# Filler matmuls on the tensor engine through the last pipeline trip and the final token scatter

A Trainium2 kernel in raw Bass, reviewed for correctness before it was run.

## The reference

~~~python
import numpy as np
import jax
import jax.numpy as jnp
def _softmax(x, axis=-1):
    return jax.nn.softmax(x, axis=axis)
def _gelu(x):
    return jax.nn.gelu(x, approximate=True)
def _silu(x):
    return jax.nn.silu(x)
def _sigmoid(x):
    return jax.nn.sigmoid(x)
def _layernorm(x, axis=-1, eps=1e-05):
    m = jnp.mean(x, axis=axis, keepdims=True)
    v = jnp.var(x, axis=axis, keepdims=True)
    return (x - m) / jnp.sqrt(v + eps)
def _scatter_add(tgt, idx, src, axis=0):
    return tgt.at[idx].add(src)
def _segment_sum(src, seg, n):
    return jax.ops.segment_sum(src, seg, n)
kernel_name = 'mk_decoder_postln_d1_seqx_r8_9555d8'
def setup_inputs(seed: int=0):
    np.random.seed(seed)
    _w = jnp.asarray
    def _rec_inputs():
        import jax
        import jax.numpy as jnp
        _rk = jax.random.key(seed)
        x = -0.000125 + 0.9999 * jax.random.normal(jax.random.fold_in(_rk, 1), (4, 256, 256), jnp.float32)
        _lenS = 256 - jax.random.randint(jax.random.fold_in(_rk, 7), (4,), 0, max(1, 256 // 4) + 1, jnp.int32)
        _lenS2 = 64 - jax.random.randint(jax.random.fold_in(_rk, 8), (4,), 0, max(1, 64 // 4) + 1, jnp.int32)
        _ctx_2048P = jax.random.normal(jax.random.fold_in(_rk, 11), (4, 16, 256), jnp.float32)
        _ctx_2048c = jax.random.dirichlet(jax.random.fold_in(_rk, 511), 0.3 * jnp.ones((16,), jnp.float32), (4, 64))
        _ctx_2048t = jnp.einsum('bsk,bkd->bsd', _ctx_2048c, _ctx_2048P)
        _ctx_2048t = _ctx_2048t * jax.lax.rsqrt(jnp.mean(jnp.square(_ctx_2048t)) + 1e-12) * 0.953939
        ctx_2048 = -0.000514642 + 1.00011 * (_ctx_2048t + 0.3 * jax.random.normal(jax.random.fold_in(_rk, 611), (4, 64, 256), jnp.float32))
        _validS = jnp.arange(256)[None, :] < _lenS[:, None]
        _validS2 = jnp.arange(64)[None, :] < _lenS2[:, None]
        _causal = jnp.tril(jnp.ones((256, 256), dtype=bool))
        mask_BxS2_bk0 = jnp.logical_not(jnp.broadcast_to(_validS2[:, :], (4, 64)))
        return (x, ctx_2048, mask_BxS2_bk0)
    x, ctx_2048, mask_BxS2_bk0 = _rec_inputs()
    def _L0_attn_setup():
        import jax, jax.numpy as jnp
        import numpy as np
        HIDDEN = 256
        N_HEADS = 16
        HEAD_DIM = HIDDEN // N_HEADS
        def rotate_half(x):
            x1, x2 = jnp.split(x, 2, axis=-1)
            return jnp.concatenate([-x2, x1], axis=-1)
        key = jax.random.key(seed)
        k0, k1, k2, k3, k4 = jax.random.split(key, 5)
        B, S = (1, 256)
        scale = 1.0 / np.sqrt(HIDDEN)
        return {'hidden_states': jax.random.normal(k0, (B, S, HIDDEN), dtype=jnp.float32), 'Wq': jax.random.normal(k1, (HIDDEN, HIDDEN), dtype=jnp.float32) * scale, 'Wk': jax.random.normal(k2, (HIDDEN, HIDDEN), dtype=jnp.float32) * scale, 'Wv': jax.random.normal(k3, (HIDDEN, HIDDEN), dtype=jnp.float32) * scale, 'Wo': jax.random.normal(k4, (HIDDEN, HIDDEN), dtype=jnp.float32) * scale, 'gate': jnp.zeros((1, N_HEADS, 1, 1), dtype=jnp.float32)}
    _L0_attn_all = _L0_attn_setup()
    _L0_attn_in = {k: v for k, v in _L0_attn_all.items() if k in ('Wq', 'Wk', 'Wv', 'Wo', 'gate')}
    del _L0_attn_all
    def _L0_xattn_setup():
        import jax, jax.numpy as jnp
        import numpy as np
        H = 256
        NH = 16
        HD = H // NH
        EPS = 1e-06
        def rmsnorm(x, w, eps=EPS):
            var = jnp.mean(x * x, axis=-1, keepdims=True)
            return x * jax.lax.rsqrt(var + eps) * w
        key = jax.random.key(seed)
        ks = jax.random.split(key, 9)
        B, L, M = (4, 512, 32)
        s = 1.0 / np.sqrt(H)
        return {'hidden_states': jax.random.normal(ks[0], (B, L, H), dtype=jnp.float32), 'memory_tokens': jax.random.normal(ks[1], (B, M, H), dtype=jnp.float32), 'memory_mask': jax.random.randint(ks[2], (B, M), 0, 2).astype(bool), 'norm_w': jnp.ones((H,), dtype=jnp.float32), 'wq': jax.random.normal(ks[3], (H, H), dtype=jnp.float32) * s, 'wk': jax.random.normal(ks[4], (H, H), dtype=jnp.float32) * s, 'wv': jax.random.normal(ks[5], (H, H), dtype=jnp.float32) * s, 'wo': jax.random.normal(ks[6], (H, H), dtype=jnp.float32) * s, 'wg': jax.random.normal(ks[7], (H, H), dtype=jnp.float32) * s}
    _L0_xattn_all = _L0_xattn_setup()
    _L0_xattn_in = {k: v for k, v in _L0_xattn_all.items() if k in ('norm_w', 'wq', 'wk', 'wv', 'wo', 'wg')}
    del _L0_xattn_all
    def _L0_ffn_setup():
        import jax, jax.numpy as jnp
        import numpy as np
        E = 64
        K = 8
        H = 256
        I = 96
        CAP = 64
        def _moe(hidden_states, gate_w, wg, wu, wd):
            B, S, Hd = hidden_states.shape
            x = hidden_states.reshape(-1, Hd)
            T = x.shape[0]
            logits = x @ gate_w.T
            probs = jax.nn.softmax(logits.astype(jnp.float32), axis=-1)
            w, sel = jax.lax.top_k(probs, K)
            w = w / jnp.sum(w, axis=-1, keepdims=True)
            w = w.astype(x.dtype)
            eid = sel.reshape(-1)
            tok = jnp.repeat(jnp.arange(T), K)
            oh = jax.nn.one_hot(eid, E, dtype=jnp.int32)
            pos = jnp.sum(jnp.cumsum(oh, axis=0) * oh, axis=-1) - 1
            valid = pos < CAP
            slot = jnp.where(valid, pos, CAP)
            xin = jnp.zeros((E, CAP + 1, Hd), x.dtype).at[eid, slot].set(x[tok])
            inp = xin[:, :CAP]
            h = jax.nn.silu(jnp.einsum('ech,ehi->eci', inp, wg)) * jnp.einsum('ech,ehi->eci', inp, wu)
            out = jnp.einsum('eci,eih->ech', h, wd)
            out_pad = jnp.concatenate([out, jnp.zeros((E, 1, Hd), out.dtype)], axis=1)
            g = out_pad[eid, slot] * (w.reshape(-1) * valid.astype(w.dtype))[:, None]
            y = jnp.zeros((T, Hd), x.dtype).at[tok].add(g)
            return y.reshape(B, S, Hd)
        key = jax.random.key(seed)
        k1, k2, k3, k4, k5 = jax.random.split(key, 5)
        hidden_states = jax.random.normal(k1, (1, 256, H), dtype=jnp.float32)
        gate_w = jax.random.normal(k2, (E, H), dtype=jnp.float32) * 0.02
        wg = jax.random.normal(k3, (E, H, I), dtype=jnp.float32) * 0.02
        wu = jax.random.normal(k4, (E, H, I), dtype=jnp.float32) * 0.02
        wd = jax.random.normal(k5, (E, I, H), dtype=jnp.float32) * 0.02
        return {'hidden_states': hidden_states, 'gate_w': gate_w, 'wg': wg, 'wu': wu, 'wd': wd}
    _L0_ffn_all = _L0_ffn_setup()
    _L0_ffn_in = {k: v for k, v in _L0_ffn_all.items() if k in ('gate_w', 'wg', 'wu', 'wd')}
    del _L0_ffn_all
    return {'x': x, 'ctx_2048': ctx_2048, 'mask_BxS2_bk0': mask_BxS2_bk0, 'L0_attn_Wq': _L0_attn_in['Wq'], 'L0_attn_Wk': _L0_attn_in['Wk'], 'L0_attn_Wv': _L0_attn_in['Wv'], 'L0_attn_Wo': _L0_attn_in['Wo'], 'L0_attn_gate': _L0_attn_in['gate'], 'L0_xattn_norm_w': _L0_xattn_in['norm_w'], 'L0_xattn_wq': _L0_xattn_in['wq'], 'L0_xattn_wk': _L0_xattn_in['wk'], 'L0_xattn_wv': _L0_xattn_in['wv'], 'L0_xattn_wo': _L0_xattn_in['wo'], 'L0_xattn_wg': _L0_xattn_in['wg'], 'L0_ffn_gate_w': _L0_ffn_in['gate_w'], 'L0_ffn_wg': _L0_ffn_in['wg'], 'L0_ffn_wu': _L0_ffn_in['wu'], 'L0_ffn_wd': _L0_ffn_in['wd']}
def reference(x, ctx_2048, mask_BxS2_bk0, L0_attn_Wq, L0_attn_Wk, L0_attn_Wv, L0_attn_Wo, L0_attn_gate, L0_xattn_norm_w, L0_xattn_wq, L0_xattn_wk, L0_xattn_wv, L0_xattn_wo, L0_xattn_wg, L0_ffn_gate_w, L0_ffn_wg, L0_ffn_wu, L0_ffn_wd):
    import jax
    import jax.numpy as jnp
    def _L0_attn_ref(hidden_states, Wq, Wk, Wv, Wo, gate):
        import jax, jax.numpy as jnp
        import numpy as np
        HIDDEN = 256
        N_HEADS = 16
        HEAD_DIM = HIDDEN // N_HEADS
        def rotate_half(x):
            x1, x2 = jnp.split(x, 2, axis=-1)
            return jnp.concatenate([-x2, x1], axis=-1)
        B, S, H = hidden_states.shape
        q = hidden_states @ Wq.T
        k = hidden_states @ Wk.T
        v = hidden_states @ Wv.T
        inv_freq = 1.0 / 10000.0 ** (jnp.arange(0, H, 2, dtype=jnp.float32) / H)
        t = jnp.arange(S, dtype=jnp.float32)
        freqs = t[:, None] * inv_freq[None, :]
        emb = jnp.concatenate([freqs, freqs], axis=-1)[None]
        cos, sin = (jnp.cos(emb), jnp.sin(emb))
        q = q * cos + rotate_half(q) * sin
        k = k * cos + rotate_half(k) * sin
        def split_heads(x):
            return x.reshape(B, S, N_HEADS, HEAD_DIM).transpose(0, 2, 1, 3)
        q, k, v = (split_heads(q), split_heads(k), split_heads(v))
        k_feat = jax.nn.elu(k) + 1.0
        memory = jnp.einsum('bhsd,bhse->bhde', k_feat, v)
        norm_term = k_feat.sum(axis=2)
        q_feat = jax.nn.elu(q) + 1.0
        mem_out = jnp.einsum('bhsd,bhde->bhse', q_feat, memory)
        denom = jnp.einsum('bhsd,bhd->bhs', q_feat, norm_term)[..., None]
        mem_out = mem_out / denom
        scale = 1.0 / jnp.sqrt(jnp.float32(HEAD_DIM))
        scores = jnp.einsum('bhqd,bhkd->bhqk', q, k) * scale
        attn = jnp.einsum('bhqk,bhkd->bhqd', jax.nn.softmax(scores, axis=-1), v)
        g = jax.nn.sigmoid(gate)
        combined = g * mem_out + (1.0 - g) * attn
        combined = combined.transpose(0, 2, 1, 3).reshape(B, S, H)
        return combined @ Wo.T
    def _L0_xattn_ref(hidden_states, memory_tokens, memory_mask, norm_w, wq, wk, wv, wo, wg):
        import jax, jax.numpy as jnp
        import numpy as np
        H = 256
        NH = 16
        HD = H // NH
        EPS = 1e-06
        def rmsnorm(x, w, eps=EPS):
            var = jnp.mean(x * x, axis=-1, keepdims=True)
            return x * jax.lax.rsqrt(var + eps) * w
        B, L, C = hidden_states.shape
        M = memory_tokens.shape[1]
        scale = HD ** (-0.5)
        x = rmsnorm(hidden_states, norm_w)
        q = (x @ wq.T).reshape(B, L, NH, HD)
        k = (memory_tokens @ wk.T).reshape(B, M, NH, HD)
        v = (memory_tokens @ wv.T).reshape(B, M, NH, HD)
        attn = jnp.einsum('blhd,bmhd->bhlm', q, k) * scale
        attn = jnp.where(memory_mask[:, None, None, :], attn, -jnp.inf)
        attn = jax.nn.softmax(attn, axis=-1)
        attn = jnp.nan_to_num(attn, nan=0.0)
        out = jnp.einsum('bhlm,bmhd->blhd', attn, v).reshape(B, L, C)
        out = out @ wo.T
        gate = jax.nn.sigmoid(x @ wg.T)
        return gate * out
    def _L0_ffn_ref(hidden_states, gate_w, wg, wu, wd):
        import jax, jax.numpy as jnp
        import numpy as np
        E = 64
        K = 8
        H = 256
        I = 96
        CAP = 64
        def _moe(hidden_states, gate_w, wg, wu, wd):
            B, S, Hd = hidden_states.shape
            x = hidden_states.reshape(-1, Hd)
            T = x.shape[0]
            logits = x @ gate_w.T
            probs = jax.nn.softmax(logits.astype(jnp.float32), axis=-1)
            w, sel = jax.lax.top_k(probs, K)
            w = w / jnp.sum(w, axis=-1, keepdims=True)
            w = w.astype(x.dtype)
            eid = sel.reshape(-1)
            tok = jnp.repeat(jnp.arange(T), K)
            oh = jax.nn.one_hot(eid, E, dtype=jnp.int32)
            pos = jnp.sum(jnp.cumsum(oh, axis=0) * oh, axis=-1) - 1
            valid = pos < CAP
            slot = jnp.where(valid, pos, CAP)
            xin = jnp.zeros((E, CAP + 1, Hd), x.dtype).at[eid, slot].set(x[tok])
            inp = xin[:, :CAP]
            h = jax.nn.silu(jnp.einsum('ech,ehi->eci', inp, wg)) * jnp.einsum('ech,ehi->eci', inp, wu)
            out = jnp.einsum('eci,eih->ech', h, wd)
            out_pad = jnp.concatenate([out, jnp.zeros((E, 1, Hd), out.dtype)], axis=1)
            g = out_pad[eid, slot] * (w.reshape(-1) * valid.astype(w.dtype))[:, None]
            y = jnp.zeros((T, Hd), x.dtype).at[tok].add(g)
            return y.reshape(B, S, Hd)
        return _moe(hidden_states, gate_w, wg, wu, wd)
    x = _layernorm(x + _L0_attn_ref(x, L0_attn_Wq, L0_attn_Wk, L0_attn_Wv, L0_attn_Wo, L0_attn_gate), axis=-1)
    x = _layernorm(x + _L0_xattn_ref(x, ctx_2048, mask_BxS2_bk0, L0_xattn_norm_w, L0_xattn_wq, L0_xattn_wk, L0_xattn_wv, L0_xattn_wo, L0_xattn_wg), axis=-1)
    x = _layernorm(x + _L0_ffn_ref(x, L0_ffn_gate_w, L0_ffn_wg, L0_ffn_wu, L0_ffn_wd), axis=-1)
    return x
_drawn_inputs = setup_inputs
def setup_inputs(seed=0):
    import zlib
    import numpy as np
    out = dict(_drawn_inputs(seed))
    spreads = {'L0_attn_gate': (0.0, 0.8), 'L0_xattn_norm_w': (1.0, 0.2)}
    factors = {'L0_ffn_gate_w': 8.0, 'L0_ffn_wg': 8.0, 'L0_ffn_wu': 8.0, 'L0_ffn_wd': 8.0}
    for name, (base, spread) in spreads.items():
        noise = np.random.default_rng([zlib.crc32(name.encode()), seed]).standard_normal(out[name].shape)
        drawn = base * np.exp(spread * noise) if base else spread * noise
        out[name] = jnp.asarray(drawn.astype(out[name].dtype))
    for name, factor in factors.items():
        out[name] = (out[name] * factor).astype(out[name].dtype)
    return out
~~~

## The kernel before

This version passed the check below.

Parts that the change does not touch are left out, as marked.

~~~python
from contextlib import ExitStack
import concourse.bass as bass
from concourse import mybir
import numpy as np
ALU = mybir.AluOpType
ACT = mybir.ActivationFunctionType
F32 = mybir.dt.float32
BF16 = mybir.dt.bfloat16
I32 = mybir.dt.int32
U8 = mybir.dt.uint8
AX = mybir.AxisListType
B, T, D = 4, 256, 256
P = 128
NT, NC = T // P, D // P
NH, HD = 16, 16
HC = NH // NC
HV = HD + 1
VW = 32
HG = P // VW
MEM = 64
E, TOPK, INNER, CAP = 64, 8, 96, 64
PAIRS = E // 2
RING = 8
LATE = 11
LATE_GRP = 4
GU_W, WD_W = 2 * 2 * NC * INNER, 2 * D
ROW = D + E + 1
NTOK = B * T
TILES = NTOK // P
ROWS = NTOK + CAP
SLOTS = E * CAP
GRING = 10
YRING = 6
CHAINS = 3
NEG = -1.0e30
GROUPS_Q = ((0, 3), (0, 2), (0, 1))
GROUPS_K = ((0, 1), (0, 1), (0, 1), (1, 2), (1, 2), (2, 3))
SPLIT_ROWS = 6 * HD
GRP = 8
W_NAMES = ("q", "k", "v", "o", "xq", "xg", "xo", "xk", "xv")
CONST = {}
# ... lines 42 to 47 left out
CONST_W = _at
PARAM_W = NH + NC
def build(nc, x_tok, x_feat, weights, router, params, ctx_feat, mask_row, mask_col, consts,
          wgu, wd, out):
    with ExitStack() as ctx:
        def sb(name, shape, dt=F32):
            return ctx.enter_context(nc.sbuf_tensor(name, shape, dt))
        def ps(name, shape, dt=F32):
            return ctx.enter_context(nc.psum_tensor(name, shape, dt))
# ... lines 57 to 130 left out
        eprob = sb("eprob", [P, NT, E])
        top = sb("top", [P, NT, TOPK])
        tsum = sb("tsum", [P, NT])
        left = sb("left", [P, NT, E])
        wrow = sb("wrow", [P, NT, E])
        keycol = sb("keycol", [P, NT])
        later = sb("later", [P, P], BF16)
        ones_sq = sb("ones_sq", [P, P], BF16)
        sel = sb("sel", [P, NT, E], BF16)
        sel_sum = sb("sel_sum", [P, NT, E], BF16)
        valid = sb("valid", [P, NT, E])
        place_val = sb("place_val", [P, NT, E])
        eight = sb("eight", [P, NT, TOPK])
        idx_slot = sb("idx_slot", [P, NT, TOPK], I32)
        idx_out = sb("idx_out", [P, PAIRS], I32)
        zeros = sb("zeros", [P, ROW])
# ... lines 147 to 175 left out
        ACCS = 2 * CHAINS
# ... lines 177 to 182 left out
        SA = ps("SA", [P, 1024])
        SB = ps("SB", [P, 1024])
        O = ps("O", [P, 2, 512])
        M = ps("M", [P, 2, 512])
        slot = (SA, SB)
        def gate_place(a):
            return O[:, 0, :] if a is not None else SA[:, 0:512]
        def context_place(a, t):
            return M if a is not None or t == 0 else O
        part_d = nc.dram_tensor("part_d", [B, 2, 3, P, NC, T], BF16, kind="Internal").ap()
        xin_d = nc.dram_tensor("xin_d", [SLOTS, ROW], F32, kind="Internal").ap()
        acc_d = [nc.dram_tensor(f"acc_d{c}", [2 * ROWS, D], F32, kind="Internal").ap() for c in range(CHAINS)]
        PER = dict(
# ... lines 196 to 202 left out
            x2=2, x2_mm=1, x2_ev=1, lg_mm=1, lmax=1, lbias=1, eprob=2, top=2, tsum=1,
            trec=1, left=2, wraw=1, wrow=2, sel=1, sel_sum=1, pos_mm=1, pval=3, eight=2, idx_slot=1, keycol=2,
            row_out=16, slotted=16 * NT * TOPK,
        )
        S = {n: ctx.enter_context(nc.semaphore(n)) for n in PER}
        for n in ("consts", "wqk_in", "wv_in", "w_in", "par_in", "ctx_in", "gates", "setup", "zeroed", "first_key", "vzero",
# ... lines 209 to 212 left out
            S[n] = ctx.enter_context(nc.semaphore(n))
        S["gu"] = [ctx.enter_context(nc.semaphore(f"gu_in{r}")) for r in range(RING)]
        S["gath"] = [ctx.enter_context(nc.semaphore(f"gathered{r}")) for r in range(GRING)]
        S["late"] = [ctx.enter_context(nc.semaphore(f"late_in{r}")) for r in range(-(-LATE // LATE_GRP))]
        S["scat"] = [ctx.enter_context(nc.semaphore(f"scatter{c}")) for c in range(CHAINS)]
        SEEDED = dict(
# ... lines 219 to 221 left out
        BASE = {n: 1 for names in SEEDED.values() for n in names}
# ... lines 223 to 249 left out
        def _(sp):
# ... lines 251 to 260 left out
            def iteration(a, b, c):
# ... lines 262 to 264 left out
                if c is not None:
# ... lines 266 to 282 left out
                    if a is None:
                        sp.wait_ge(S["zeroed"], 2)
                        sp.dma_start(xin_d.rearrange("(p s) r -> s p r", s=P),
                                     zeros[:].unsqueeze(1).broadcast_to([P, PAIRS, ROW])).then_inc(S["zero_out"], 16)
                        for n in range(CHAINS):
                            sp.dma_start(acc_d[n].rearrange("(p r) d -> p r d", p=P),
                                         zeros[:, 0:D].unsqueeze(1).broadcast_to([P, 2 * ROWS // P, D])
                                         ).then_inc(S["zero_out"], 16)
                if a is not None and b is None:
# ... lines 292 to 305 left out
            def load_rows(p):
                sp.dma_start(gath(p), xin_d[p * P:(p + 1) * P]).then_inc(S["gath"][p % GRING], 16)
            need(sp, "slotted", B - 1)
            for p in range(GRING):
                load_rows(p)
# ... lines 311 to 332 left out
        def _(pool):
# ... lines 334 to 339 left out
            nc.gpsimd.memset(ones_row[:], 1.0).then_inc(S["setup"], 1)
            nc.gpsimd.memset(ones_sq[:], 1.0).then_inc(S["setup"], 1)
            nc.gpsimd.memset(sel_sum[:], 0.0).then_inc(S["setup"], 1)
            nc.gpsimd.memset(mean_of[:], 1.0 / D).then_inc(S["setup"], 1)
# ... lines 344 to 365 left out
            def into_slots(b):
                if b == 0:
                    pool.wait_ge(S["zero_out"], 16 * (1 + CHAINS))
                need(pool, "idx_slot", b)
                need(pool, "wrow", b)
                need(pool, "x2", b)
                need(pool, "keycol", b, 1)
                for t in range(NT):
                    for k in range(TOPK):
                        nc.gpsimd.indirect_dma_start(
                            xin_d, bass.IndirectOffsetOnAxis(ap=idx_slot[:, t, k:k + 1], axis=0), row[:, t, :], None,
                            bounds_check=SLOTS - 1, oob_is_err=False).then_inc(S["slotted"], 16)
            def iteration(a, b, c):
                if b is not None:
# ... lines 380 to 383 left out
                    for n in range(NC):
                        nc.gpsimd.tensor_tensor(
                            xk_blk[:, n], xk_f[:, n, bass.ds(b, 1), :].broadcast_to([P, HC, MEM]),
                            con[:, CONST["xhead_of_row"]].unsqueeze(2).broadcast_to([P, HC, MEM]), ALU.mult
                        ).then_inc(S["kblk"], 1)
                    if b >= 1:
# ... lines 390 to 416 left out
        def _(act):
# ... lines 418 to 424 left out
            def setup():
                act.wait_ge(S["xk_mm"], 1)
                nc.scalar.activation(xk_f[:].rearrange("p c b m -> p (c b m)"), M[:, 0, :], ACT.Copy).then_inc(S["xk_ev"], 1)
                nc.scalar.activation(k_op[SPLIT_ROWS:P],
                                     con[SPLIT_ROWS:P, CONST["place_of_row"]].unsqueeze(2).broadcast_to([32, NH, T]),
                                     ACT.Copy).then_inc(S["k_rows"], 1)
                nc.scalar.activation(identb[:], ident, ACT.Copy).then_inc(S["k_rows"], 1)
                nc.scalar.activation(later[:], con[:, CONST["later"]], ACT.Copy).then_inc(S["k_rows"], 1)
            def iteration(a, b, c):
# ... lines 434 to 483 left out
                if a is not None:
                    need(act, "nmax_mm", a)
                    for i in range(2):
                        nc.scalar.activation(q_op[SPLIT_ROWS:P, 4 * i:4 * i + 4],
                                             SB[0:32, 0:512].bitcast(BF16)[:, 0:T].unsqueeze(1).broadcast_to([32, 4, T]),
                                             ACT.Copy).then_inc(S["nmax_rows"], 1)
                    exp_group(0)
# ... lines 491 to 534 left out
                if a is not None:
                    need(act, "mixed_mm", a)
                    nc.scalar.activation(mixed_f[:].rearrange("p c t -> p (c t)"), SB[:, 0:512], ACT.Copy).then_inc(S["mixed_ev"], 1)
                if b is not None:
                    router_exp()
# ... lines 540 to 567 left out
        def _(dve):
# ... lines 569 to 571 left out
            def setup():
# ... lines 573 to 579 left out
                nc.vector.tensor_copy(maskf[:], maskc[:]).then_inc(S["maskf"], 1)
                nc.vector.tensor_scalar(mbias[:], maskr[:].unsqueeze(2).broadcast_to([1, B, HC, MEM]), -1.0, -NEG,
                                        ALU.add, ALU.mult).then_inc(S["mbias"], 1)
                dve.wait_ge(S["maskf"], 1)
                nc.vector.tensor_copy(xv_m[:, :, :, HD:HV], maskf[:].unsqueeze(2).unsqueeze(3).broadcast_to([P, B, NH, 1])
                                      ).then_inc(S["xv_ev"], 1)
                for b in range(B):
                    if b % 2 == 0:
                        dve.wait_ge(S["xv_mm"], b // 2 + 1)
                    nc.vector.tensor_scalar(xv_m[:, b, :, 0:HD],
                                            SB[:, b * D:(b + 1) * D].rearrange("p (h d) -> p h d", h=NH),
                                            maskf[:, b:b + 1], None, ALU.mult).then_inc(S["xv_ev"], 1)
                dve.wait_ge(S["xv_ev"], 1 + B)
# ... lines 593 to 597 left out
            def folded():
# ... lines 599 to 606 left out
                for i, w in enumerate(("xq", "xg")):
                    nc.vector.tensor_tensor(w_sb[w][:], w_sb[w][:], M[:, 1, i * D:(i + 1) * D].unsqueeze(1).broadcast_to([P, NC, D]),
                                            ALU.subtract).then_inc(S["fold"], 1)
                nc.vector.tensor_tensor(router_sb[:], router_sb[:], M[:, 0, 0:E].unsqueeze(1).broadcast_to([P, NC, E]),
                                        ALU.subtract).then_inc(S["fold"], 1)
            def statistics(b, ln):
# ... lines 613 to 625 left out
            def scores_less_max(a, b, t):
# ... lines 627 to 629 left out
                need(dve, "xmax", b, t + 1)
                nc.vector.tensor_tensor(xp[:, t], sc, xmax[:, t].unsqueeze(2).broadcast_to([P, NH, MEM]),
                                        ALU.subtract).then_inc(S["xsub"], 1)
            def iteration(a, b, c):
# ... lines 634 to 638 left out
                def rotate():
# ... lines 640 to 642 left out
                    nc.vector.tensor_tensor(rot_a[:].rearrange("p a c t -> p (a c) t"), src,
                                            cos.unsqueeze(1).broadcast_to([P, 2 * NC, T]), ALU.mult).then_inc(S["rot"], 1)
                    nc.vector.tensor_tensor(rot_b[:].rearrange("p a c t -> p (a c) t"), src,
                                            sin.unsqueeze(1).broadcast_to([P, 2 * NC, T]), ALU.mult).then_inc(S["rot"], 1)
                    need(dve, "rot", c)
                    prev(dve, "low", c)
# ... lines 649 to 659 left out
                def memory_heads():
                    need(dve, "mem_mm", c)
                    nc.vector.tensor_tensor(
                        memory[:].rearrange("p c (h v) -> p c h v", v=HV),
                        O[:, 0, 0:NC * HC * HV].rearrange("p (c h v) -> p c h v", c=NC, h=HC),
                        con[:, CONST["head_of_row"]].unsqueeze(1).unsqueeze(3).broadcast_to([P, NC, HC, HV]), ALU.mult
                    ).then_inc(S["memory"], 1)
                def memory_out():
# ... lines 668 to 670 left out
                    need(dve, "r_lin", a, 1)
                    nc.vector.tensor_tensor(r_lin[:], r_lin[:], gate_mem[:].unsqueeze(1).broadcast_to([P, NT, NH]),
                                            ALU.mult).then_inc(S["r_lin"], 1)
                    need(dve, "r_lin", a)
                    nc.vector.tensor_tensor(mix_a[:], lin[:, :, :, 0:HD], r_lin[:].unsqueeze(3).broadcast_to([P, NT, NH, HD]),
                                            ALU.mult).then_inc(S["mix"], 1)
                def context_out():
# ... lines 678 to 683 left out
                    nc.vector.tensor_tensor(xatt[:].rearrange("p t (h d) -> p t h d", h=NH), xo[:, :, :, 0:HD],
                                            rsum[:].unsqueeze(3).broadcast_to([P, NT, NH, HD]), ALU.mult).then_inc(S["xatt"], 1)
                def second_norm():
                    need(dve, "xo_mm", b)
# ... lines 688 to 694 left out
                def rows():
                    prev(dve, "row_out", b)
                    if b >= 1:
                        need(dve, "slotted", b - 1)
                    dve.wait_ge(S["first_key"], 1)
                    nc.vector.tensor_copy(row[:, :, D + E], keycol[:]).then_inc(S["keycol"], 1)
# ... lines 701 to 731 left out
                def slots():
# ... lines 733 to 737 left out
                    nc.vector.scalar_tensor_tensor(place_val[:], pos.rearrange("p (t e) -> p t e", t=NT), -1.0,
                                                   con[:, CONST["base_slot"]].unsqueeze(1).broadcast_to([P, NT, E]),
                                                   ALU.mult, ALU.add).then_inc(S["pval"], 1)
                    need(dve, "pval", b, 2)
# ... lines 742 to 745 left out
                    need(dve, "eight", b)
                    nc.vector.tensor_scalar(idx_slot[:], eight[:], -1.0, float(SLOTS), ALU.mult, ALU.add).then_inc(S["idx_slot"], 1)
                    nc.vector.tensor_tensor(sel_sum[:], sel_sum[:], sel[:], ALU.add).then_inc(S["sel_sum"], 1)
                def mix():
# ... lines 750 to 752 left out
                    need(dve, "r_att", a, 1)
                    nc.vector.tensor_tensor(r_att[:], r_att[:], gate_att[:].unsqueeze(1).broadcast_to([P, NT, NH]),
                                            ALU.mult).then_inc(S["r_att"], 1)
                    need(dve, "r_att", a)
                    nc.vector.tensor_tensor(mix_b[:], att[:, :, :, 0:HD], r_att[:].unsqueeze(3).broadcast_to([P, NT, NH, HD]),
                                            ALU.mult).then_inc(S["mix"], 1)
                    need(dve, "mix", a)
# ... lines 760 to 771 left out
                if a is not None:
# ... lines 773 to 781 left out
                    for i in range(2, 4):
                        nc.vector.tensor_copy(q_op[SPLIT_ROWS:P, 4 * i:4 * i + 4],
                                              SB[0:32, 512:1024].bitcast(BF16)[:, 0:T].unsqueeze(1).broadcast_to([32, 4, T])
                                              ).then_inc(S["nmax_rows2"], 1)
                if b is not None:
# ... lines 787 to 802 left out
                if a is not None:
                    need(dve, "o_mm", a)
                    need(dve, "xt_in", a)
                    nc.vector.tensor_tensor(res[:].rearrange("p t d -> p (t d)"), SB[:, 512:1024],
                                            xt[:].rearrange("p t d -> p (t d)"), ALU.add).then_inc(S["res1"], 1)
                    statistics(a, 1)
# ... lines 809 to 868 left out
                if i >= 2:
                    row_shift(i - 2)
        @block.tensor
        def _(pe):
            seed(pe, SEEDED["tensor"])
            def mm(o, l, r, start=True, stop=True):
                return nc.tensor.matmul(o, l, r, start=start, stop=stop)
            def setup():
                pe.wait_ge(S["ctx_in"], 48)
                pe.wait_ge(S["w_in"], 16 * 7)
                project_ctx = [(o, c) for o in range(NC) for c in range(NC)]
                for o, c in project_ctx:
                    i = mm(M[:, 0, o * 256:(o + 1) * 256], w_sb["xk"][:, c, o * P:(o + 1) * P], ctx_sb[:, c, :, 0, :],
                           c == 0, c == NC - 1)
                i.then_inc(S["xk_mm"], 1)
                for b in range(B):
                    for c in range(NC):
                        i = mm(SB[:, b * D:(b + 1) * D], ctx_sb[:, c, b], w_sb["xv"][:, c], c == 0, c == NC - 1)
                    if b % 2:
                        i.then_inc(S["xv_mm"], 1)
            def folded():
                pe.wait_ge(S["setup"], 6)
                pe.wait_ge(S["w_in"], 16 * 7)
                pe.wait_ge(S["xk_ev"], 1)
                for c in range(NC):
                    mm(M[:, 0, 0:E], mean_of[:], router_sb[:, c], c == 0, c == NC - 1)
                pe.wait_ge(S["fold"], 2 * NC)
                for i, w in enumerate(("xq", "xg")):
                    for c in range(NC):
                        m = mm(M[:, 1, i * D:(i + 1) * D], mean_of[:], w_sb[w][:, c], c == 0, c == NC - 1)
                m.then_inc(S["fold_mm"], 1)
            def project(dst, wname, src):
                for o in range(NC):
                    for c in range(NC):
                        i = mm(dst[:, o * T:(o + 1) * T], w_sb[wname][:, c, o * P:(o + 1) * P], src[:, c, :], c == 0, c == NC - 1)
                return i
            def project_tok(dst, wname, src):
                for t in range(NT):
                    for c in range(NC):
                        i = mm(dst[:, t * D:(t + 1) * D], src[:, c, t * P:(t + 1) * P], w_sb[wname][:, c], c == 0, c == NC - 1)
                return i
            def turn(dst, src):
                for t in range(NT):
                    for c in range(NC):
                        i = nc.tensor.transpose(dst[:, c * T + t * P:c * T + (t + 1) * P], src[:, t, c * P:(c + 1) * P], ident)
                return i
            def iteration(a, b, c):
                def first(g):
                    if g == 0:
                        need(pe, "op_in", a)
                        prev(pe, "mix", a)
                    if g == 1:
                        prev(pe, "res1", a)
                        if b is None:
                            pe.wait_ge(S["xv_ev"], 1 + B)
                    if g >= 2:
                        need(pe, "s1_max", a, g - 1)
                    for n in range(2 * NT):
                        j, t = 2 * g + n // NT, n % NT
                        i = mm(slot[g % 2][:, n * T:(n + 1) * T], q_op[0:SPLIT_ROWS, j, t * P:(t + 1) * P],
                               k_op[0:SPLIT_ROWS, j, :])
                    i.then_inc(S["s1_mm"], 1)
                def maxima_turned():
                    need(pe, "nmax_lo", a)
                    if b is None:
                        pe.wait_ge(S["k_rows"], 2)
                    for n in range(2):
                        for t in range(NT):
                            i = nc.tensor.transpose(SB[0:32, n * 512:(n + 1) * 512].bitcast(BF16)[:, t * P:(t + 1) * P],
                                                    nmax_parts[:, t].rearrange("p s h -> p (s h)"), identb[:])
                    i.then_inc(S["nmax_mm"], 1)
                def second(g):
                    if g < 2:
                        need(pe, "s1_max", a)
                    else:
                        need(pe, "s2_exp", a, g - 1)
                    if g == 0:
                        need(pe, "nmax_rows", a, 1)
                    elif g == 1:
                        need(pe, "nmax_rows", a)
                        need(pe, "nmax_rows2", a)
                    for i in range(2):
                        j = place_of(2 * g + i)
                        for k in range(NT):
                            n = i * NT + k
                            m = mm(slot[g % 2][:, n * T:(n + 1) * T], k_op[:, j, k * P:(k + 1) * P], q_op[:, j, :])
                    m.then_inc(S["s2_mm"], 1)
                def weighted(g):
                    if g == 0:
                        need(pe, "mix", a, 1)
                        if c is not None:
                            need(pe, "rot", c)
                    need(pe, "s2_exp", a, g + 1)
                    for k in range(NT):
                        for i in range(2):
                            h = 2 * g + i
                            r, q = h % HG, h // HG
                            m = mm(O[r * VW:(r + 1) * VW, q // 2, (q % 2) * T:(q % 2 + 1) * T], vaug[:, k, h, :],
                                   probs[:, g % 2, i, k, :], k == 0, k == NT - 1)
                    m.then_inc(S["av_mm"], 1)
                def attention_turned(half):
                    need(pe, "att_ev", a, half + 1)
                    for t in range(NT):
                        for n in (2 * half, 2 * half + 1):
                            i = nc.tensor.transpose(SA[:, t * 512 + n * P:t * 512 + (n + 1) * P], att_f[:, n, t * P:(t + 1) * P], ident)
                    return i
                def queries():
                    need(pe, "xf_in", c)
                    if a is not None:
                        need(pe, "mix", a, 1)
                    if b is not None:
                        need(pe, "gate_th", b)
                    project(O[:, 0, :], "q", xf)
                def keys_of_self():
                    project(O[:, 1, :], "k", xf).then_inc(S["qk_mm"], 1)
                def values():
                    if a is None:
                        need(pe, "rot", c)
                        pe.wait_ge(S["wv_in"], 16)
                    project_tok(O[:, 0, :], "v", xf).then_inc(S["v_mm"], 1)
                def key_features():
                    need(pe, "feat", c)
                    if a is not None:
                        need(pe, "att_ev", a)
                    if a is None:
                        pe.wait_ge(S["consts"], 16)
                    for t in range(NT):
                        for n in range(NC):
                            i = nc.tensor.transpose(O[:, 1, t * D + n * P:t * D + (n + 1) * P], feat[:, 1, n, t * P:(t + 1) * P], ident)
                    i.then_inc(S["kfeat_mm"], 1)
                def memory_products():
                    need(pe, "v_ev", c)
                    need(pe, "kfeat_ev", c)
                    for n in range(NC):
                        for t in range(NT):
                            i = mm(O[:, 0, n * HC * HV:(n + 1) * HC * HV], kfeat_tok[:, t, n * P:(n + 1) * P],
                                   vaug[:, t, n * HC:(n + 1) * HC, 0:HV], t == 0, t == NT - 1)
                    i.then_inc(S["mem_mm"], 1)
                def memory_read():
                    need(pe, "memory", c)
                    for t in range(NT):
                        for n in range(NC):
                            i = mm(O[:, t, n * HC * HV:(n + 1) * HC * HV], feat[:, 0, n, t * P:(t + 1) * P], memory[:, n])
                    i.then_inc(S["lin_mm"], 1)
                def context_scores(t):
                    need(pe, "kblk", b)
                    if t == 0:
                        need(pe, "xq_ev", b)
                    elif a is not None:
                        need(pe, "xsub", b, t)
                    dst = context_place(a, t)
                    for n in range(NC):
                        mm(dst[:, n, :], xq_f[:, n, t * P:(t + 1) * P], xk_blk[:, n], True, False)
                        i = mm(dst[:, n, :], ones_row[:], mbias[:, bass.ds(b, 1)].rearrange("o b h m -> o (b h m)"), False, True)
                    i.then_inc(S["x_mm"], 1)
                def context_turned(t):
                    need(pe, "xexp", b, t + 1)
                    dst = context_place(a, t)
                    if a is None:
                        need(pe, "xsub", b, t + 1)
                    elif t == 0:
                        need(pe, "xsub", b)
                    else:
                        need(pe, "xpt_ev", b, t)
                    for j in range(NH // 2):
                        i = nc.tensor.transpose(dst[:, j // 4, (j % 4) * P:(j % 4 + 1) * P],
                                                xp[:, t, 2 * j:2 * j + 2, :].rearrange("p h m -> p (h m)"), ident)
                    i.then_inc(S["xpt_mm"], 1)
                def context_weighted(t):
                    need(pe, "xpt_ev", b)
                    for j in range(NH // 2):
                        i = mm(M[:, t, 2 * j * HV:(2 * j + 2) * HV], xp_t[:, t, j, :],
                               xv_blk[:, bass.ds(b, 1), j].rearrange("p b e v -> p (b e v)"))
                    i.then_inc(S["xav_mm"], 1)
                def context_out(step):
                    if step == 0:
                        need(pe, "xatt", b)
                        turn(M[:, 0, :], xatt).then_inc(S["xatt_mm"], 1)
                    else:
                        need(pe, "xatt_ev", b)
                        project_tok(M[:, 1, :], "xo", xatt_f).then_inc(S["xo_mm"], 1)
                def router_rows():
                    need(pe, "res2", b)
                    turn(M[:, 0, :], res).then_inc(S["x2_mm"], 1)
                def router_scores():
                    need(pe, "x2_ev", b)
                    for t in range(NT):
                        for n in range(NC):
                            i = mm(M[:, 1, t * E:(t + 1) * E], x2_f[:, n, t * P:(t + 1) * P], router_sb[:, n], n == 0, n == NC - 1)
                    i.then_inc(S["lg_mm"], 1)
                def slot_counts():
                    need(pe, "sel", b)
                    prev(pe, "sel_sum", b)
                    pe.wait_ge(S["k_rows"], 3)
                    for t in range(NT):
                        dst = M[:, 1, 256 + t * E:256 + (t + 1) * E]
                        mm(dst, later[:], sel[:, t], True, False)
                        if t == 1:
                            mm(dst, ones_sq[:], sel[:, 0], False, False)
                        mm(dst, ones_sq[:], sel_sum[:, 0], False, False)
                        i = mm(dst, ones_sq[:], sel_sum[:, 1], False, True)
                    i.then_inc(S["pos_mm"], 1)
                if a is not None:
                    first(0)
                    first(1)
                    first(2)
                if b is not None:
                    pe.wait_ge(S["setup"], 6)
                    pe.wait_ge(S["xk_ev"], 1)
                    pe.wait_ge(S["mbias"], 1)
                    pe.wait_ge(S["xv_blk"], 2)
                    pe.wait_ge(S["fold"], 2 * NC + 3)
                    need(pe, "res1", b)
                    prev(pe, "eprob", b)
                    prev(pe, "pval", b)
                    turn(M[:, 0, :], res).then_inc(S["x1_mm"], 1)
                if a is not None:
                    first(3)
                    first(4)
                if b is not None:
                    need(pe, "x1_ev", b)
                    project(M[:, 1, :], "xq", x1_f).then_inc(S["xq_mm"], 1)
                if a is not None:
                    first(5)
                    first(6)
                if b is not None:
                    context_scores(0)
                if c is not None and b is None:
                    queries()
                if a is not None:
                    first(7)
                if b is not None:
                    if a is not None:
                        need(pe, "mix", a, 1)
                    if a is None:
                        context_scores(1)
                    project_tok(gate_place(a), "xg", x1_f).then_inc(S["gate_mm"], 1)
                if a is not None:
                    if b is not None:
                        context_scores(1)
                    maxima_turned()
                if c is not None and b is not None:
                    queries()
                if a is not None:
                    second(0)
                    second(1)
                if c is not None:
                    keys_of_self()
                if a is not None:
                    second(2)
                if b is not None:
                    context_turned(0)
                    context_turned(1)
                if a is not None:
                    weighted(0)
                if b is not None:
                    context_weighted(0)
                if a is not None:
                    weighted(1)
                if a is not None:
                    second(3)
                if b is not None:
                    context_weighted(1)
                if a is not None:
                    weighted(2)
                    second(4)
                    weighted(3)
                    second(5)
                if b is not None:
                    context_out(0)
                if a is not None:
                    weighted(4)
                if b is not None:
                    context_out(1)
                if a is not None:
                    second(6)
                    weighted(5)
                    second(7)
                    weighted(6)
                    attention_turned(0)
                    weighted(7)
                    attention_turned(1).then_inc(S["att_mm"], 1)
                if b is not None:
                    router_rows()
                if c is not None and a is None:
                    values()
                if c is not None:
                    key_features()
                if b is not None:
                    router_scores()
                if a is not None:
                    need(pe, "mixed", a)
                    turn(SB[:, 0:512], mixed).then_inc(S["mixed_mm"], 1)
                    if c is not None:
                        values()
                    need(pe, "mixed_ev", a)
                    project_tok(SB[:, 512:1024], "o", mixed_f).then_inc(S["o_mm"], 1)
                if b is not None:
                    slot_counts()
                if c is not None:
                    memory_products()
                if c is not None and a is None:
                    setup()
                if c is not None:
                    memory_read()
                if a is None and b is None:
                    folded()
            pe.wait_ge(S["wqk_in"], 32)
            pipelined(pe, iteration)
            for i in range(PAIRS + 3):
                if i < PAIRS:
                    pe.wait_ge(S["gath"][i % GRING], 16 * (i // GRING + 1))
                    if i >= 2:
                        pe.wait_ge(S["xin"], i - 1)
                    for c in range(NC):
                        m = nc.tensor.transpose(O[:, i % 2, c * P:(c + 1) * P], gath(i)[:, c * P:(c + 1) * P], ident)
                    m.then_inc(S["gt_mm"], 1)
                if 1 <= i <= PAIRS:
                    p = i - 1
                    pe.wait_ge(S["xin"], p + 1)
                    pe.wait_ge(*loaded(p))
                    if p >= 2:
                        pe.wait_ge(S["hid"], 2 * (p - 1))
                    for e in range(2):
                        h = slice(e * CAP, (e + 1) * CAP)
                        for c in range(NC):
                            m = mm(M[h, p % 2, 0:2 * INNER], xin[:, p % 2, c, h],
                                   place(p)[0][:, e, c].rearrange("p u i -> p (u i)"), c == 0, c == NC - 1)
                    m.then_inc(S["gu_mm"], 1)
                if 2 <= i <= PAIRS + 1:
                    p = i - 2
                    pe.wait_ge(S["hid"], 2 * (p + 1))
                    if p >= 2:
                        pe.wait_ge(S["hid_ev"], p - 1)
                    nc.tensor.transpose(slot[p % 2][0:INNER, 512:512 + P], hid[:, p % 2, :], ident).then_inc(S["hid_mm"], 1)
                if i >= 3:
                    p = i - 3
                    pe.wait_ge(S["hid_ev"], p + 1)
                    if p >= 2:
                        pe.wait_ge(S["yw"], p - 1)
                    for e in range(2):
                        h = slice(e * CAP, (e + 1) * CAP)
                        m = mm(slot[p % 2][h, 0:D], hid_f[:, p % 2, h], place(p)[1][:, e])
                    m.then_inc(S["wd_mm"], 1)
def place_of(h):
    return (h % HC) * NC + h // HC
_IN = ["x_tok", "x_feat", "weights", "router", "params", "ctx_feat", "mask_row", "mask_col", "consts",
       "wgu", "wd"]
def lay_out(i):
    f = np.float32
    x = np.asarray(i["x"])
    x = np.concatenate([x, np.zeros_like(x[:1])])
    a = {"x_tok": x.reshape(B + 1, NT, P, D).transpose(0, 2, 1, 3),
         "x_feat": x.transpose(0, 2, 1).reshape(B + 1, NC, P, T).transpose(0, 2, 1, 3)}
    perm = np.arange(D).reshape(NC, HC, HD).transpose(0, 2, 1).ravel()
    ws = {"q": np.asarray(i["L0_attn_Wq"])[perm].T, "k": np.asarray(i["L0_attn_Wk"])[perm].T,
# ... lines 1225 to 1228 left out
    a["router"] = np.asarray(i["L0_ffn_gate_w"]).T.reshape(NC, P, E).transpose(1, 0, 2)
    gate = np.broadcast_to(np.asarray(i["L0_attn_gate"]).reshape(1, NH), (P, NH))
    a["params"] = np.concatenate([gate, np.asarray(i["L0_xattn_norm_w"]).reshape(NC, P).T], 1)
    c = np.asarray(i["ctx_2048"]).transpose(2, 0, 1).reshape(NC, P, B, 1, MEM).transpose(1, 0, 2, 3, 4)
    a["ctx_feat"] = np.broadcast_to(c, (P, NC, B, 2, MEM))
    m = np.asarray(i["mask_BxS2_bk0"])
    a["mask_row"] = m[None]
# ... lines 1236 to 1255 left out
def kernel(**inputs):
# ... lines 1257 to 1260 left out
    args = [nc.dram_tensor(n, a.shape, mybir.dt.from_np(a.dtype), kind="ExternalInput").ap() for n, a in arrays.items()]
    out = nc.dram_tensor("out", (NTOK // P, P, D), F32, kind="ExternalOutput").ap()
# ... lines 1263 to 1266 left out
~~~

## The change

The change keeps the PE array busy while the last batch runs alone through cross-attention, the router and slotting, and while its token rows are scattered, so that the expert phase begins at the warm clock. `spare_products(n)` issues 512-column bf16 matmuls of `ones_sq` into `SB[:, 0:512]`, which that trip does not otherwise use. `last_chain` places a tuned number of them before each long wait, only when `a is None`. After the pipeline, four more follow each completed scatter, paced by the `slotted` count.

~~~diff
--- before.py
+++ after.py
@@ -911,9 +911,15 @@
                 for t in range(NT):
                     for c in range(NC):
                         i = nc.tensor.transpose(dst[:, c * T + t * P:c * T + (t + 1) * P], src[:, t, c * P:(c + 1) * P], ident)
                 return i
+            def spare_products(n):
+                for _ in range(n):
+                    mm(SB[:, 0:512], ones_sq[:], ones_sq[:].unsqueeze(1).broadcast_to([P, 4, P]))
             def iteration(a, b, c):
+                def last_chain(n):
+                    if a is None:
+                        spare_products(n)
                 def first(g):
                     if g == 0:
                         need(pe, "op_in", a)
                         prev(pe, "mix", a)
@@ -1012,8 +1018,9 @@
                     i.then_inc(S["lin_mm"], 1)
                 def context_scores(t):
                     need(pe, "kblk", b)
                     if t == 0:
+                        last_chain(3)
                         need(pe, "xq_ev", b)
                     elif a is not None:
                         need(pe, "xsub", b, t)
                     dst = context_place(a, t)
@@ -1021,8 +1028,9 @@
                         mm(dst[:, n, :], xq_f[:, n, t * P:(t + 1) * P], xk_blk[:, n], True, False)
                         i = mm(dst[:, n, :], ones_row[:], mbias[:, bass.ds(b, 1)].rearrange("o b h m -> o (b h m)"), False, True)
                     i.then_inc(S["x_mm"], 1)
                 def context_turned(t):
+                    last_chain((8, 1)[t])
                     need(pe, "xexp", b, t + 1)
                     dst = context_place(a, t)
                     if a is None:
                         need(pe, "xsub", b, t + 1)
@@ -1034,30 +1042,36 @@
                         i = nc.tensor.transpose(dst[:, j // 4, (j % 4) * P:(j % 4 + 1) * P],
                                                 xp[:, t, 2 * j:2 * j + 2, :].rearrange("p h m -> p (h m)"), ident)
                     i.then_inc(S["xpt_mm"], 1)
                 def context_weighted(t):
+                    last_chain((4, 0)[t])
                     need(pe, "xpt_ev", b)
                     for j in range(NH // 2):
                         i = mm(M[:, t, 2 * j * HV:(2 * j + 2) * HV], xp_t[:, t, j, :],
                                xv_blk[:, bass.ds(b, 1), j].rearrange("p b e v -> p (b e v)"))
                     i.then_inc(S["xav_mm"], 1)
                 def context_out(step):
                     if step == 0:
+                        last_chain(5)
                         need(pe, "xatt", b)
                         turn(M[:, 0, :], xatt).then_inc(S["xatt_mm"], 1)
                     else:
+                        last_chain(2)
                         need(pe, "xatt_ev", b)
                         project_tok(M[:, 1, :], "xo", xatt_f).then_inc(S["xo_mm"], 1)
                 def router_rows():
+                    last_chain(6)
                     need(pe, "res2", b)
                     turn(M[:, 0, :], res).then_inc(S["x2_mm"], 1)
                 def router_scores():
+                    last_chain(2)
                     need(pe, "x2_ev", b)
                     for t in range(NT):
                         for n in range(NC):
                             i = mm(M[:, 1, t * E:(t + 1) * E], x2_f[:, n, t * P:(t + 1) * P], router_sb[:, n], n == 0, n == NC - 1)
                     i.then_inc(S["lg_mm"], 1)
                 def slot_counts():
+                    last_chain(11)
                     need(pe, "sel", b)
                     prev(pe, "sel_sum", b)
                     pe.wait_ge(S["k_rows"], 3)
                     for t in range(NT):
@@ -1077,16 +1091,18 @@
                     pe.wait_ge(S["xk_ev"], 1)
                     pe.wait_ge(S["mbias"], 1)
                     pe.wait_ge(S["xv_blk"], 2)
                     pe.wait_ge(S["fold"], 2 * NC + 3)
+                    last_chain(10)
                     need(pe, "res1", b)
                     prev(pe, "eprob", b)
                     prev(pe, "pval", b)
                     turn(M[:, 0, :], res).then_inc(S["x1_mm"], 1)
                 if a is not None:
                     first(3)
                     first(4)
                 if b is not None:
+                    last_chain(2)
                     need(pe, "x1_ev", b)
                     project(M[:, 1, :], "xq", x1_f).then_inc(S["xq_mm"], 1)
                 if a is not None:
                     first(5)
@@ -1174,8 +1190,13 @@
                 if a is None and b is None:
                     folded()
             pe.wait_ge(S["wqk_in"], 32)
             pipelined(pe, iteration)
+            need(pe, "idx_slot", B - 1)
+            for k in range(NT * TOPK):
+                need(pe, "slotted", B - 1, 16 * (k + 1))
+                spare_products(4)
+            spare_products(4)
             for i in range(PAIRS + 3):
                 if i < PAIRS:
                     pe.wait_ge(S["gath"][i % GRING], 16 * (i // GRING + 1))
                     if i >= 2:
~~~

## The check

The check is the build for the chip, then a run in the instruction-level simulator with its race detector on. The run must end, and the outputs must be finite and agree with the reference within bounds. The ways it can end:

A. it passes
B. a data race: two accesses to the same memory (SBUF, PSUM or DRAM) that nothing orders, a PSUM bank conflict among them
C. a semaphore race: a wait that different increments can meet, or an increment or clear that is not ordered with a wait and can change what the wait sees
D. deadlock or hang: instructions wait on each other for ever, whether the build finds the cycle, the simulator stops, or the run times out
E. NaN or inf turns up in an output or on the way
F. wrong values: finite, but they differ from the reference by more than the check allows
G. a read of memory that was never written or still holds another tile's data, or an access out of bounds
H. the build refuses the kernel: no space, an operand or instruction that the hardware rules do not allow, or a check of the builder such as low-precision accumulation
I. the chip stops the program with an error

## The review, before the run

**PSUM target.** `SB` is [P, 1024] fp32, so `SB[:, 0:512]` is its first bank.
- The last reader of that bank is ScalarE's copy into `mixed_f`. The PE waits for it with `need(pe, "mixed_ev", a)` before the `o` projection of the previous trip.
- Earlier readers are closed as well: `second` waits for `s1_max`, `nmax_rows` and `nmax_rows2`, and `weighted(7)` waits for the eighth `s2_exp`.
- `last_chain(10)` stands before `need(pe, "res1", b)`, so VectorE may still be reading the `o` result. That result is in `SB[:, 512:1024]`, the other bank, so nothing collides.

**Use in the last trip.** With `a is None`, `gate_place` gives `SA[:, 0:512]` and `context_place` gives `M` or `O`. The other visible products go to `M`, so no live data in `SB` is overwritten. In the expert phase `slot[1]` is `SB`, but its first write is a later PE matmul with `start=True`. Neither old data nor old written-bits matter there.

**Operands.** `ones_sq` is filled by a Pool memset under `setup`. The last trip runs `pe.wait_ge(S["setup"], 6)` before its first `last_chain`. Each product is 128, which is finite. The moving operand is [P, 4, P] with step 0 in the middle, 512 elements into one bank. Other matmuls already pair a 3-D moving operand with a 2-D output. A zero step on the PE has no precedent in the visible code, which leaves a small build risk.

**Scope of `last_chain`.** Its callers all run under `b is not None`, so `a is None` selects only the drain trip. The first trip, with `b` also None, never reaches them. The filler carries no increment, so existing counts do not move.

**Deadlock.** The tail waits need `idx_slot` of batch 3 and all 16 scatters. The PE has already issued `slot_counts`, and Pool issues the scatters without waiting for later PE work. SP's row loads need the same full count anyway. No cycle appears.

**The `slotted` waits.** `slotted` grows by 16 × 2 × 8 = 256 per batch, so batch 3 takes it from 768 to 1024. The loop `need(pe, "slotted", B - 1, 16 * (k + 1))` waits at 784, 800, …, 1024.

The 16 `indirect_dma_start` calls in `into_slots` are issued back to back, with no wait between them and one shared semaphore. Any of the 16 can supply the increment that reaches 784, and any subset of k+1 can meet wait k. Only the last wait, at 1024, needs all of them. `need(pe, "idx_slot", B - 1)` orders the PE after the index computation, but it does not order the scatters among themselves.

The Trainium skill's page "DMA: Bandwidth & Descriptors" says DMAs are not ordered by sharing a queue or engine, that increments of DMAs in flight on one semaphore mix, and that each in-flight slot should have its own semaphore.

The visible older waits follow that rule:
- `slotted` is waited on only at whole batches, and VectorE's `need(dve, "slotted", b - 1)` in `rows` comes before `keycol`, which Pool needs before the next scatters.
- `ctx_in` is waited on at 48, `w_in` at 16 × 7 and `zero_out` at its total.
- Ring loads use separate semaphores, such as `S["gath"][p % GRING]`.

The 15 partial waits break that pattern. No data depends on them, so values would be right. A detector that asks whether a wait is met by a determined set of increments should still object. They would be accepted only if it treats DMAs from Pool's queue as completing in order.

**Numerics.** Nothing reads a filler result, so outputs are unchanged.

The least trusted place is the `slotted` pacing loop.

Chances: A 0.28, B 0.04, C 0.60, D 0.02, E 0.01, F 0.01, G 0.01, H 0.03, I 0.00.

Forecast: C

## The result

The version failed with a semaphore race.

~~~text
SemaphoreRace: PE (I-3795) waits for semaphore $188 slotted >= 784, which can be met by Pool (I-667) (incremented it to 784) and also by Pool (I-712) (incremented it to 1024): on hardware the wait may pass after either.
~~~

## The repair

A later version passed the same check. Against the failing version:

~~~diff
--- before.py
+++ after.py
@@ -1185,23 +1185,19 @@
                     memory_products()
                 if c is not None and a is None:
                     setup()
                 if c is not None:
                     memory_read()
                 if a is None and b is None:
                     folded()
             pe.wait_ge(S["wqk_in"], 32)
             pipelined(pe, iteration)
-            need(pe, "idx_slot", B - 1)
-            for k in range(NT * TOPK):
-                need(pe, "slotted", B - 1, 16 * (k + 1))
-                spare_products(4)
-            spare_products(4)
+            spare_products(108)
             for i in range(PAIRS + 3):
                 if i < PAIRS:
                     pe.wait_ge(S["gath"][i % GRING], 16 * (i // GRING + 1))
                     if i >= 2:
                         pe.wait_ge(S["xin"], i - 1)
                     for c in range(NC):
                         m = nc.tensor.transpose(O[:, i % 2, c * P:(c + 1) * P], gath(i)[:, c * P:(c + 1) * P], ident)
                     m.then_inc(S["gt_mm"], 1)
                 if 1 <= i <= PAIRS:
~~~

## Why

**The lines.** The fault is the pacing loop after the pipeline:

`for k in range(NT * TOPK):`
`need(pe, "slotted", B - 1, 16 * (k + 1))`

It asks the PE to step forward once for each completed scatter. `slotted` cannot express that.

**The arithmetic.** `PER` gives `slotted=16 * NT * TOPK`, which is 16 × 2 × 8 = 256 per batch. Three full batches bring the semaphore to 768. Batch 3 then raises it to 1024, and the sixteen waits ask for 784, 800, … up to 1024. The message quotes both ends: a wait for `slotted >= 784` and increments to 784 and to 1024.

**Why several increments can meet one wait.** In `into_slots`, Pool waits for `idx_slot`, `wrow`, `x2` and `keycol`. It then runs through `t` and `k` and issues sixteen `indirect_dma_start` calls, each with `.then_inc(S["slotted"], 16)`. No wait stands between the calls, so all sixteen can be in flight on one semaphore.

No wait orders their increments on that semaphore. In the simulated run I-667 brought the count to 784 and I-712 brought it to 1024. The tool takes the increments as unordered: with I-712's 16 in place of I-667's, the count would also go from 768 to 784 and release the same wait. That is the tool's "may pass after either".

`need(pe, "idx_slot", B - 1)` does not help. It places the PE after the index computation and says nothing of the order among the scatters.

**Why the older waits are sound.** Batches do not mix. VectorE's `rows` has `need(dve, "slotted", b - 1)` before its `keycol` copy, and Pool needs `keycol` before it scatters again. So 768 is complete before any increment of batch 3. A wait for a whole batch, such as `need(sp, "slotted", B - 1)`, needs all sixteen increments, and their order does not matter. That wait was in the version before the change, which passed. The first fifteen new waits ask for a part of the batch; the sixteenth, at 1024, asks for all of it.

**The repair.** What removes the race is the deletion of the `need(pe, "slotted", …)` line with its loop. The PE then holds no wait on `slotted`. This is a cure and not a silencing. The waits guarded no data, because `spare_products` reads the constant `ones_sq` and writes `SB[:, 0:512]`, which no printed line reads before the expert phase writes the columns it uses there (`0:D`). The order that the expert phase does need still comes from SP's whole-batch wait and the `gath` semaphores.

The cost is that pacing by event becomes pacing by count: 108 fillers in a row in place of 16 × 4 + 4 = 68 spread over the scatters. The number 108 is a matter of timing and does not touch the race. By the code, the removal of the `idx_slot` wait was not needed to remove it either, though that was not run alone. The `last_chain` calls and the zero-step moving operand stay in the repaired version, which passed, so they are not at fault.

**What is not settled.** The tool names the wait at 784 only. By the same reasoning the waits from 800 to 1008 would be reported too, and a single wait at 1024 would be accepted; neither was run. Whether the 108 fillers keep the clock warm as well as the paced ones is not shown.

## On a chip

By the printed code, no wrong result would follow: a wait that passes early only moves filler products in time, and nothing reads their output. The ambiguity itself is real on a chip, since the Trainium skill's page "DMA: Bandwidth & Descriptors" says that DMAs are not ordered by their queue and that increments of DMAs in flight on one semaphore mix; with a consumer of the scattered rows behind such a wait, stale data could be read.

## The review in hindsight

The forecast and the cause were right. The deciding step was to compute the real thresholds (784, 800, …, 1024) and set them against sixteen scatters "issued back to back, with no wait between them and one shared semaphore". The comparison with the visible older waits on DMA semaphores, which ask for whole batches or totals or use a semaphore per ring slot, showed that the new loop broke a rule those waits kept. The review also separated two questions that are easy to merge: whether data depends on the wait, and whether the wait is met by a determined set of increments.

One statement is slightly too weak: "any subset of k+1 can meet wait k". The skill page says that all 16 engines of a software-generated DMA post their own +1. On a chip, then, 784 can be reached by single increments from several scatters before any one of them has fully landed. This does not alter the forecast.

## What to carry to other kernels

When a change adds a wait on an existing semaphore, list every increment that may be in flight at that moment and ask whether the threshold needs all of them. A partial threshold over several DMAs that are in flight together on one semaphore identifies none of them, even if they are issued from one queue in program order. Check whether the wait can ask for the full total with no later increment able to fill it, whether each in-flight DMA can have its own semaphore, or whether the wait guards no data and serves timing alone, so that it can go. Here the race detector refused such a wait although no data depended on it.
